# A change to a kernel

A Trainium2 kernel in raw Bass. Each change is traced through the code before it is run; then its result is given, and at the end why.

## The inputs

The reference program's inputs, by name, type and shape:

~~~text
dense_ctx: float32 [2048, 16]
ids: int32 [2048, 16]
tbl_0: float32 [1000, 256]
tbl_1: float32 [1250, 256]
tbl_2: float32 [1000, 256]
tbl_3: float32 [12500, 256]
tbl_4: float32 [1000, 256]
tbl_5: float32 [1250, 256]
tbl_6: float32 [1250, 256]
tbl_7: float32 [12500, 256]
tbl_8: float32 [1000, 256]
tbl_9: float32 [12500, 256]
tbl_10: float32 [12500, 256]
tbl_11: float32 [12500, 256]
tbl_12: float32 [1250, 256]
tbl_13: float32 [1250, 256]
tbl_14: float32 [12500, 256]
tbl_15: float32 [1250, 256]
W_top1: float32 [64, 512]
b_top1: float32 [512]
W_top2: float32 [512, 256]
b_top2: float32 [256]
W_top3: float32 [256, 1]
L0_rec_Ws: float32 [3, 16, 256]
L0_rec_bs: float32 [3, 16]
~~~

## The kernel

This version passes the check below.

~~~python
from contextlib import ExitStack
import numpy as np
import concourse.bass as bass
from concourse import mybir
F32 = mybir.dt.float32
I32 = mybir.dt.int32
U32 = mybir.dt.uint32
ALU = mybir.AluOpType
ACT = mybir.ActivationFunctionType
P = 128
NF = 16
E = 256
HALVES = 2
NL = 3
NQ = 4
QF = NF // NQ
GROUPS = 4
GR = P // GROUPS
BANK = 512
BLOCK = QF * QF * P
UNITS = ((1, 0), (2, 0), (2, 1), (3, 0), (3, 1), (3, 2))
NU = len(UNITS)
PARTS = ("u0", "u1", "u2", "sq", "u3", "u4", "u5", "i0", "i1")
PAIRS = (("u0", "u1"), ("u2", "sq"), ("u3", "u4"), ("u5",), ("i0", "i1"))
LAST_PARTS = ("u0", "u1", "u2", "sq", "u3", "i0", "u4", "i1", "u5")
LAST_PAIRS = (("u0", "u1"), ("u2", "sq"), ("u3", "u4"), ("i0", "i1"), ("u5",))
NPARTS, NPAIRS = len(PARTS), len(PAIRS)
TILES = NQ * HALVES
TBANK = {(0, 0): 2, (0, 1): 2, (1, 0): 2, (1, 1): 0, (2, 0): 1, (2, 1): 2, (3, 0): 0, (3, 1): 1}
TFORMER = {(0, 0): (2, 1), (0, 1): (0, 0), (1, 0): (0, 1), (1, 1): (3, 0),
           (2, 0): (3, 1), (2, 1): (1, 0), (3, 0): (1, 1), (3, 1): (2, 0)}
FIRST_TBANK = TBANK | {(0, 0): 0, (0, 1): 1}
FIRST_TFORMER = {(1, 1): (0, 0), (2, 0): (0, 1), (2, 1): (1, 0), (3, 0): (1, 1), (3, 1): (2, 0)}
FIRST_READ = (1, 0)
WARM = {"first": 28, "second": 22, "last": 14, "tail": 10, "end": 8}
PROD_RING = 3
INTRA = 6
VECTOR_INNER = (1,)
PIECES = 2
OP = NF // PIECES
SLICES = 4
TURN = ("feat", "mlp_a", "mlp_b", "yt", "mlp_c")
MLP_SLOTS = ("mlp_a", "mlp_b", "mlp_c")
MLP_GROUP = 4
MLP_STEPS = 7
TAIL_GROUPS = (3, 1)
LAST_OP = 4
TAIL_MOVERS = (("scalar",) * 4 + ("vector",) * 3,
               ("scalar", "vector", "scalar", "vector", "scalar", "vector", "scalar"))
TAIL_ORDER = tuple((0, i) for i in range(6)) + tuple((1, i) for i in range(4)) + ((0, 6), (1, 4), (1, 5), (1, 6))
VECTOR_SUMS = {(2, 2): 8, (1, 1): 7, (1, 2): 8}
def build(nc, tables, ids, w0t, w12t, bias0, bias12, dense, w1, b1, w2, b2, w3,
          identity, sel0, fold, y_out):
    NB = ids.shape[1] // NF
    H1, H2 = w1.shape[1], w2.shape[2]
    M1, M2 = H1 // P, H2 // P
    KH = w1.shape[0]
    ND = dense.shape[0]
    NT = NB // MLP_GROUP - 1
    LAST = NB - 1
    MC = MLP_GROUP * P
    with ExitStack() as ctx:
        def sb(name, shape, dt=F32):
            return ctx.enter_context(nc.sbuf_tensor(name, shape, dt))
        def ps(name, shape):
            return ctx.enter_context(nc.psum_tensor(name, shape, F32))
        def sem(name):
            return ctx.enter_context(nc.semaphore(name))
        x_rows = sb("x_rows", [P, 2, NF, E])
        xt = sb("xt", [P, 2, HALVES, NF, P])
        sq = sb("sq", [P, HALVES, NF * P])
        prod = sb("prod", [P, PROD_RING, HALVES, BLOCK])
        intra = sb("intra", [P, 2, HALVES, 2, INTRA * P])
        relu0 = sb("relu0", [P, 2, BANK])
        zs_sb = sb("zs_sb", [P, P])
        yt_sb = sb("yt_sb", [P, QF, P])
        z_all = sb("z_all", [P, 2, NL, NF])
        y_last = sb("y_last", [P, QF, GROUPS, 2, LAST_OP])
        outer = sb("outer", [P, PIECES, OP, NF * NF])
        feat = sb("feat", [KH, NB * P])
        h1 = sb("h1", [P, M1, MC])
        h2 = sb("h2", [P, M2, MC])
        y_row = sb("y_row", [1, MC])
        zeros = sb("zeros", [P, NF * NF])
        ids_sb = sb("ids_sb", [P, NB * NF], I32)
        w0_sb = sb("w0_sb", [P, HALVES, 2, GR])
        w12_sb = sb("w12_sb", [P, HALVES, GR])
        bias0_sb = sb("bias0_sb", [P, 1])
        bias12_sb = sb("bias12_sb", [P, 2, NF])
        ident = sb("ident", [P, P])
        sel0_sb = sb("sel0_sb", [P, 3, GR])
        fold_sb = sb("fold_sb", [P, NF])
        w1_sb = sb("w1_sb", [KH, H1])
        b1_sb = sb("b1_sb", [P, M1])
        w2_sb = sb("w2_sb", [P, M1, H2])
        b2_sb = sb("b2_sb", [P, M2])
        w3_sb = sb("w3_sb", [P, M2])
        t_ps = ps("t_ps", [P, 3, QF, P])
        z_ps = ps("z_ps", [P, 2, BANK])
        y_ps = ps("y_ps", [P, QF, GROUPS, 2, NF])
        turn_ps = ps("turn_ps", [P, BANK])
        zs_ps = ps("zs_ps", [P, BANK])
        ident_loaded = sem("ident_loaded")
        setup_loaded = sem("setup_loaded")
        ids_first = sem("ids_first")
        ids_loaded = sem("ids_loaded")
        mlp_loaded = sem("mlp_loaded")
        gathered = [[sem(f"gathered{par}{q}") for q in range(NQ)] for par in range(2)]
        transposed = sem("transposed")
        copied = sem("copied")
        squared = sem("squared")
        multiplied = sem("multiplied")
        pool_multiplied = sem("pool_multiplied")
        intra_first = sem("intra_first")
        intra_done = sem("intra_done")
        intra_shared = sem("intra_shared")
        contracted = sem("contracted")
        rectified = sem("rectified")
        summed = sem("summed")
        zs_moved = sem("zs_moved")
        folded = sem("folded")
        z0_moved = sem("z0_moved")
        z_ready = sem("z_ready")
        y_turned = sem("y_turned")
        outer_done = sem("outer_done")
        y_copied = sem("y_copied")
        pool_outer = sem("pool_outer")
        sliced = sem("sliced")
        zeroed = sem("zeroed")
        vector_summed = sem("vector_summed")
        vector_moved = sem("vector_moved")
        turn_ready = sem("turn_ready")
        turn_moved = sem("turn_moved")
        tail_ready = sem("tail_ready")
        tail_moved = sem("tail_moved")
        stored = sem("stored")
        SETUP_LOADS = 6
        MLP_LOADS = 6
        GATHER = 16 * QF
        block = ctx.enter_context(nc.Block())
        def tile(b, q, half):
            return TILES * b + HALVES * q + half
        def pairs_of(b):
            return LAST_PAIRS if b == LAST else PAIRS
        def part(b, name):
            return NPARTS * b + (LAST_PARTS if b == LAST else PARTS).index(name)
        def tbank(b, q, half):
            return (FIRST_TBANK if b == 0 else TBANK)[q, half]
        def copies(b, q, half):
            return tile(b, q, 1 - half if (b, q) == (0, FIRST_READ[0]) else half) + 1
        def weights_of(names):
            return 1 if "sq" in names else 3 - len(names) if len(names) == 1 else 0
        def pair_no(b, k):
            return NPAIRS * b + k
        def product(b, u, half):
            return HALVES * (NU * b + u) + half
        def last_unit():
            return x_rows[:, (LAST - 1) % 2, :, :].rearrange("p (h f) e -> p h (f e)", h=HALVES)
        def unit_part(m):
            return part(m // NU, f"u{m % NU}")
        def vector_sums(b, layer):
            return VECTOR_SUMS.get((NB - b, layer), 0)
        def z_count(b, layer):
            n = 2 * NF * b + NF * layer
            return n - vector_count(b, layer)
        def vector_count(b, layer):
            return sum(n for (back, at), n in VECTOR_SUMS.items() if (NB - back, at) <= (b, layer))
        def slices(b, layer):
            return SLICES if (b, layer) < (LAST - 1, 2) else 0
        def op(b):
            return LAST_OP if b == LAST else OP
        def vector_channels(b):
            return NF - LAST_OP if b == LAST else NF
        def piece(b, layer, o):
            return 2 * PIECES * b + vector_channels(b) // op(b) * (layer - 1) + o // op(b)
        def mlp_slot(frame, kind):
            t, at = divmod(frame - MLP_GROUP - 1, MLP_GROUP)
            s = MLP_SLOTS.index(kind)
            if t < 0 or frame > LAST:
                return None
            if kind == "mlp_c":
                done = t if frame == LAST else t - 1
                return (done, M1 + M2, range(M2)) if done >= 0 and (at == 0 or frame == LAST) else None
            if at < 2:
                return t, 2 * at + s, range(1)
            if frame == LAST:
                return t, M1 + s, range(M1)
            return t, M1 + at - 2, range(M1 // 2 * s, M1 // 2 * (s + 1))
        def ends_step(frame, kind):
            at = mlp_slot(frame, kind)
            return at is not None and at[2].stop in (1, M2 if at[1] == M1 + M2 else M1)
        def has_turn(frame, kind):
            if kind == "feat":
                return 0 <= frame - 2 < NB
            if kind in MLP_SLOTS:
                return ends_step(frame, kind)
            return frame < NB
        def turn(frame, kind):
            before = sum(has_turn(f, k) for f in range(frame) for k in TURN)
            return before + sum(has_turn(frame, k) for k in TURN[:TURN.index(kind)])
        def mlp_turn(t, i):
            for frame in range(NB):
                for kind in MLP_SLOTS:
                    if ends_step(frame, kind) and mlp_slot(frame, kind)[:2] == (t, i):
                        return turn(frame, kind)
        def tail_moves(g, i, engine):
            return sum(TAIL_MOVERS[at][step] == engine for at, step in TAIL_ORDER[:TAIL_ORDER.index((g, i))])
        def wait_tail_moved(waiter, g, i):
            engine = TAIL_MOVERS[g][i]
            moved = {"scalar": tail_moved, "vector": vector_moved}[engine]
            waiter.wait_ge(moved, tail_moves(g, i, engine) + 1)
        def tail_bank(g, i):
            lo, hi = tail_columns(g)
            n = hi - lo
            if i == M1 + M2:
                at = 0 if g == 0 else MC - n
                return t_ps[0:1, 2 if g == 0 else 0, :, :].rearrange("p f s -> p (f s)")[:, at:at + n]
            if g == 0 and i < 3:
                return t_ps[:, i, :, :].rearrange("p f s -> p (f s)")[:, 0:n]
            if g == 0:
                return (z_ps[:, 0, 0:n], z_ps[:, 1, 0:n], zs_ps[:, 0:n])[i - 3]
            if i < 2:
                return t_ps[:, i, :, :].rearrange("p f s -> p (f s)")[:, 0:n]
            return (z_ps[:, 0, 0:n], z_ps[:, 1, 0:n], zs_ps[:, 0:n], turn_ps[:, 0:n])[i - 2]
        def tail_columns(g):
            first = sum(TAIL_GROUPS[:g]) * P
            return first, first + TAIL_GROUPS[g] * P
        @block.sync
        def _(sp):
            sp.dma_start(ids_sb[:, 0:NF], ids[:, 0:NF]).then_inc(ids_first, 16)
            sp.dma_start(ident[:, :], identity).then_inc(ident_loaded, 16)
            sp.wait_ge(gathered[0][0], GATHER)
            sp.dma_start(ids_sb[:, NF:], ids[:, NF:]).then_inc(ids_loaded, 16)
            sp.dma_start(w0_sb[:, :, :, :], w0t).then_inc(setup_loaded, 16)
            sp.dma_start(bias0_sb[:, :], bias0).then_inc(setup_loaded, 16)
            sp.dma_start(sel0_sb[:, :, :], sel0).then_inc(setup_loaded, 16)
            sp.dma_start(w12_sb[:, :, :], w12t).then_inc(setup_loaded, 16)
            sp.dma_start(bias12_sb[:, :, :], bias12).then_inc(setup_loaded, 16)
            sp.dma_start(fold_sb[:, :], fold).then_inc(setup_loaded, 16)
            sp.wait_ge(gathered[0][NQ - 1], GATHER)
            sp.dma_start(feat[KH - ND:KH, :], dense).then_inc(mlp_loaded, 16)
            sp.dma_start(w1_sb[:, :], w1).then_inc(mlp_loaded, 16)
            sp.dma_start(b1_sb[:, :], b1).then_inc(mlp_loaded, 16)
            sp.dma_start(w2_sb[:, :, :], w2).then_inc(mlp_loaded, 16)
            sp.dma_start(b2_sb[:, :], b2).then_inc(mlp_loaded, 16)
            sp.dma_start(w3_sb[:, :], w3).then_inc(mlp_loaded, 16)
            for t in range(NT):
                sp.wait_ge(turn_moved, mlp_turn(t, MLP_STEPS - 1) + 1)
                sp.dma_start(y_out[:, t * MC:(t + 1) * MC], y_row[:, :]).then_inc(stored, 16)
            for g in range(len(TAIL_GROUPS)):
                lo, hi = tail_columns(g)
                wait_tail_moved(sp, g, MLP_STEPS - 1)
                sp.dma_start(y_out[:, NT * MC + lo:NT * MC + hi], y_row[:, lo:hi]).then_inc(stored, 16)
            sp.wait_ge(stored, 16 * (NT + len(TAIL_GROUPS)))
        @block.gpsimd
        def _(pool):
            def gather(b, first, last):
                if not b < NB:
                    return
                par = b % 2
                for f in range(first, last):
                    if b >= 2 and (f == first or f % QF == 0):
                        pool.wait_ge(transposed, tile(b - 2, f // QF, 1) + 1)
                    pool.indirect_dma_start(
                        out=x_rows[:, par, f, :], out_offset=None, in_=tables[f],
                        in_offset=bass.IndirectOffsetOnAxis(ap=ids_sb[:, NF * b + f:NF * b + f + 1].bitcast(U32), axis=0),
                    ).then_inc(gathered[par][f // QF], 16)
            def inner_pairs(b, pair, apart):
                pool.wait_ge(copied, tile(b, 2 * pair + 1, 1) + 1)
                pool.wait_ge(contracted, part(b - 1, f"i{pair}") + 1)
                x = xt[:, b % 2, :, 2 * pair * QF:(2 * pair + 2) * QF, :].rearrange("p h (q i) s -> p h q (i s)", i=QF)
                q = 1 if pair == 0 and b in VECTOR_INNER else 0
                for d in apart:
                    at = sum(QF - nearer for nearer in range(1, d)) * P
                    n = (QF - d) * P
                    pool.tensor_tensor(intra[:, pair, :, q:, at:at + n], x[:, :, q:, 0:n],
                                       x[:, :, q:, d * P:d * P + n], ALU.mult).then_inc(intra_done, 1)
            def multiply_last_unit(half):
                q, r = UNITS[NU - 1]
                pool.wait_ge(copied, tile(LAST, q, half) + 1)
                pool.wait_ge(transposed, tile(LAST - 1, NQ - 1, 1) + 1)
                pool.tensor_tensor(
                    last_unit()[:, half, :].rearrange("p (f g s) -> p f g s", f=QF, g=QF),
                    xt[:, LAST % 2, half, q * QF:(q + 1) * QF, :].unsqueeze(2).to_broadcast([P, QF, QF, P]),
                    xt[:, LAST % 2, half, r * QF:(r + 1) * QF, :].unsqueeze(1).to_broadcast([P, QF, QF, P]),
                    ALU.mult).then_inc(pool_multiplied, 1)
            def outer_last(layer):
                if layer == 1:
                    pool.wait_ge(y_copied, 1)
                    pool.wait_ge(z0_moved, NB)
                pool.wait_ge(z_ready, z_count(LAST, layer - 1))
                pool.wait_ge(vector_summed, vector_count(LAST, layer - 1))
                o = NF - LAST_OP
                y = y_last[:, :, :, layer - 1, :].rearrange("p f c o -> p o (f c)")
                pool.tensor_tensor(
                    outer[:, o // OP, o % OP:o % OP + LAST_OP, :].rearrange("p o (f g) -> p o f g", f=NF),
                    y.unsqueeze(3).to_broadcast([P, LAST_OP, NF, NF]),
                    z_all[:, LAST % 2, layer - 1, :].unsqueeze(1).unsqueeze(1).to_broadcast([P, LAST_OP, NF, NF]),
                    ALU.mult).then_inc(pool_outer, 1)
            pool.wait_ge(ids_first, 16)
            gather(0, 0, NF)
            pool.wait_ge(ids_loaded, 16)
            gather(1, 0, NF)
            gather(2, 0, QF)
            for b in range(1, NB):
                inner_pairs(b, 0, (1,))
                gather(b + 1, QF, 2 * QF)
                inner_pairs(b, 0, (2, 3))
                gather(b + 1, 2 * QF, 3 * QF)
                inner_pairs(b, 1, (1,))
                gather(b + 1, 3 * QF, NF)
                inner_pairs(b, 1, (2, 3))
                gather(b + 2, 0, QF)
            multiply_last_unit(0)
            multiply_last_unit(1)
            outer_last(1)
            outer_last(2)
        @block.vector
        def _(dve):
            def multiply(b, u):
                q, r = UNITS[u]
                par = b % 2
                m = NU * b + u
                for half in range(HALVES):
                    if (b, q, half) == (0, *FIRST_READ):
                        dve.wait_ge(transposed, tile(b, q, half) + 1)
                    else:
                        dve.wait_ge(copied, copies(b, q, half))
                    if half == 0 and m >= PROD_RING:
                        dve.wait_ge(contracted, unit_part(m - PROD_RING) + 1)
                    dve.tensor_tensor(
                        prod[:, m % PROD_RING, half, :].rearrange("p (f g s) -> p f g s", f=QF, g=QF),
                        t_ps[:, tbank(b, q, half), :, :].unsqueeze(2).to_broadcast([P, QF, QF, P]),
                        xt[:, par, half, r * QF:(r + 1) * QF, :].unsqueeze(1).to_broadcast([P, QF, QF, P]),
                        ALU.mult).then_inc(multiplied, 1)
            def inner_pairs_first(q):
                dve.wait_ge(copied, tile(0, q, 1) + 1)
                x = xt[:, 0, :, q * QF:(q + 1) * QF, :].rearrange("p h i s -> p h (i s)")
                at = 0
                for d in (1, 2, 3):
                    n = (QF - d) * P
                    dve.tensor_tensor(intra[:, q // 2, :, q % 2, at:at + n], x[:, :, 0:n], x[:, :, d * P:d * P + n],
                                      ALU.mult).then_inc(intra_first, 1)
                    at += n
            def inner_pairs_shared(b):
                if b not in VECTOR_INNER:
                    return
                dve.wait_ge(copied, tile(b, 0, 1) + 1)
                dve.wait_ge(contracted, part(b - 1, "i0") + 1)
                x = xt[:, b % 2, :, 0:QF, :].rearrange("p h i s -> p h (i s)")
                at = 0
                for d in (1, 2, 3):
                    n = (QF - d) * P
                    dve.tensor_tensor(intra[:, 0, :, 0, at:at + n], x[:, :, 0:n], x[:, :, d * P:d * P + n],
                                      ALU.mult).then_inc(intra_shared, 1)
                    at += n
            def outer_piece(b, layer, o):
                if not 0 <= b < NB:
                    return
                n = op(b)
                m = NF - slices(b, layer)
                if m < NF:
                    dve.wait_ge(sliced, SLICES * (2 * b + layer))
                else:
                    if layer == 1:
                        dve.wait_ge(z0_moved, b + 1)
                        dve.wait_ge(y_turned, b + 1)
                        if b == LAST:
                            dve.wait_ge(y_copied, 1)
                    dve.wait_ge(z_ready, z_count(b, layer - 1))
                    dve.wait_ge(vector_summed, vector_count(b, layer - 1))
                y = y_ps[:, :, :, layer - 1, o:o + n].rearrange("p f c o -> p o (f c)")
                dve.tensor_tensor(
                    outer[:, o // OP, o % OP:o % OP + n, :].rearrange("p o (f g) -> p o f g", f=NF)[:, :, :, 0:m],
                    y.unsqueeze(3).to_broadcast([P, n, NF, m]),
                    z_all[:, b % 2, layer - 1, 0:m].unsqueeze(1).unsqueeze(1).to_broadcast([P, n, NF, m]),
                    ALU.mult).then_inc(outer_done, 1)
            def outer_pieces(b, layer):
                for o in range(0, vector_channels(b), op(b)):
                    outer_piece(b, layer, o)
            def vector_sum(b, layer, first, last):
                dve.wait_ge(zeroed, 1)
                for o in range(first, last):
                    if o < vector_channels(b):
                        dve.wait_ge(outer_done, piece(b, layer, o) + 1)
                    else:
                        dve.wait_ge(pool_outer, layer)
                    dve.scalar_tensor_tensor(
                        outer[:, o // OP, o % OP, :], outer[:, o // OP, o % OP, :],
                        bias12_sb[:, layer - 1, o:o + 1], zeros[:, :], ALU.add, ALU.max,
                        accum_out=z_all[:, b % 2, layer, o:o + 1]).then_inc(vector_summed, 1)
            def tail_vector_move(g, i):
                lo, hi = tail_columns(g)
                src = tail_bank(g, i)
                dve.wait_ge(tail_ready, TAIL_ORDER.index((g, i)) + 1)
                if i == M1 + M2:
                    dve.wait_ge(stored, 16 * NT)
                    dve.tensor_copy(y_row[:, lo:hi], src).then_inc(vector_moved, 1)
                    return
                out, bias = (h1[:, i, lo:hi], b1_sb[:, i:i + 1]) if i < M1 else (h2[:, i - M1, lo:hi], b2_sb[:, i - M1:i - M1 + 1])
                dve.tensor_scalar(out, src, bias, 0.0, ALU.add, ALU.max).then_inc(vector_moved, 1)
            dve.memset(zeros[:, :], 0.0).then_inc(zeroed, 1)
            for frame in range(LAST):
                b = frame
                if b == 0:
                    inner_pairs_first(0)
                multiply(b, 0)
                if b == 0:
                    inner_pairs_first(1)
                multiply(b, 1)
                multiply(b, 2)
                if b == 0:
                    inner_pairs_first(2)
                outer_pieces(b - 1, 1)
                multiply(b, 3)
                multiply(b, 4)
                multiply(b, 5)
                if b == 0:
                    inner_pairs_first(3)
                inner_pairs_shared(b)
                outer_pieces(b - 1, 2)
            multiply(LAST, 0)
            multiply(LAST, 1)
            multiply(LAST, 2)
            multiply(LAST, 3)
            outer_pieces(LAST - 1, 1)
            multiply(LAST, 4)
            outer_pieces(LAST - 1, 2)
            vector_sum(LAST - 1, 2, 8, 16)
            outer_pieces(LAST, 1)
            vector_sum(LAST, 1, 9, 16)
            outer_pieces(LAST, 2)
            vector_sum(LAST, 2, 8, 16)
            tail_vector_move(0, 4)
            tail_vector_move(0, 5)
            tail_vector_move(1, 1)
            tail_vector_move(1, 3)
            tail_vector_move(0, 6)
            tail_vector_move(1, 5)
        @block.scalar
        def _(act):
            def copy_tile(b, q, half):
                if not b < NB:
                    return
                act.wait_ge(transposed, tile(b, q, half) + 1)
                if (b, q, half) == (0, *FIRST_READ):
                    act.wait_ge(multiplied, product(b, 0, half) + 1)
                if (q, half) == (0, 0) and b >= 2:
                    act.wait_ge(multiplied, product(b - 1, 0, 0))
                    act.wait_ge(turn_ready, turn(b - 2, "yt") + 1)
                    if b == 2:
                        act.wait_ge(intra_first, 3 * NQ)
                    else:
                        act.wait_ge(intra_done, INTRA * (b - 2))
                    if b - 2 in VECTOR_INNER:
                        act.wait_ge(intra_shared, 3 * (VECTOR_INNER.index(b - 2) + 1))
                act.activation(xt[:, b % 2, half, q * QF:(q + 1) * QF, :], t_ps[:, tbank(b, q, half), :, :],
                               ACT.Copy).then_inc(copied, 1)
            def square(b, half):
                if half == 0:
                    act.wait_ge(copied, tile(b, 3, 1) + 1)
                    if b > 0:
                        act.wait_ge(contracted, part(b - 1, "sq") + 1)
                act.activation(sq[:, half, :], xt[:, b % 2, half, :, :].rearrange("p f s -> p (f s)"),
                               ACT.Square).then_inc(squared, 1)
            def rectify(b, k):
                if not 0 <= b < NB:
                    return
                m = pair_no(b, k)
                act.wait_ge(contracted, part(b, pairs_of(b)[k][-1]) + 1)
                if m >= 2:
                    act.wait_ge(summed, m - 1)
                n = INTRA * 2 // GROUPS * P if pairs_of(b)[k][0] == "i0" else BANK
                act.activation(relu0[:, m % 2, 0:n], z_ps[:, m % 2, 0:n], ACT.Relu,
                               bias=bias0_sb[:, :]).then_inc(rectified, 1)
            def move_zs(b):
                if not 0 <= b < NB:
                    return
                act.wait_ge(summed, pair_no(b, NPAIRS - 1) + 1)
                act.activation(zs_sb[:, :], zs_ps[:, 0:P], ACT.Copy).then_inc(zs_moved, 1)
            def move_z0(b):
                if not 0 <= b < NB:
                    return
                act.wait_ge(folded, b + 1)
                act.activation(z_all[:, b % 2, 0, :], zs_ps[:, P:P + NF], ACT.Copy).then_inc(z0_moved, 1)
            def move_yt(b):
                if not b < NB:
                    return
                act.wait_ge(turn_ready, turn(b, "yt") + 1)
                act.activation(yt_sb[:, :, :].rearrange("p f s -> p (f s)"), turn_ps[:, :],
                               ACT.Copy).then_inc(turn_moved, 1)
            def slice_outer(b, layer):
                if b < 0 or slices(b, layer) == 0:
                    return
                if layer == 1:
                    act.wait_ge(z0_moved, b + 1)
                    act.wait_ge(y_turned, b + 1)
                if layer == 2 or b > 0:
                    act.wait_ge(z_ready, z_count(b, layer - 1))
                y = y_ps[:, :, :, layer - 1, :].rearrange("p f c o -> p o (f c)")
                out = outer[:, :, :, :].rearrange("p k i (f g) -> p (k i) f g", f=NF)
                for g in range(NF - SLICES, NF):
                    act.activation(out[:, :, :, g], y, ACT.Copy,
                                   scale=z_all[:, b % 2, layer - 1, g:g + 1]).then_inc(sliced, 1)
            def sum_outer(b, layer, first, last):
                if not 0 <= b < NB:
                    return
                for o in range(first, min(last, NF - vector_sums(b, layer))):
                    if o == first or o % op(b) == 0:
                        act.wait_ge(outer_done, piece(b, layer, o) + 1)
                    act.activation(outer[:, o // OP, o % OP, :], outer[:, o // OP, o % OP, :], ACT.Relu,
                                   bias=bias12_sb[:, layer - 1, o:o + 1],
                                   accum_out=z_all[:, b % 2, layer, o:o + 1]).then_inc(z_ready, 1)
            def move_feat(b):
                if not 0 <= b < NB:
                    return
                act.wait_ge(turn_ready, turn(b + 2, "feat") + 1)
                act.activation(feat[0:NL * NF, b * P:(b + 1) * P], turn_ps[0:NL * NF, 0:P],
                               ACT.Copy).then_inc(turn_moved, 1)
            def copy_y_last():
                act.wait_ge(y_turned, NB)
                act.activation(y_last[:, :, :, :, :], y_ps[:, :, :, :, NF - LAST_OP:NF], ACT.Copy).then_inc(y_copied, 1)
            def mlp_move(t, i):
                act.wait_ge(turn_ready, mlp_turn(t, i) + 1)
                if t == 0 and i == 0:
                    act.wait_ge(mlp_loaded, 16 * MLP_LOADS)
                if i < M1:
                    act.activation(h1[:, i, :], turn_ps[:, :], ACT.Relu,
                                   bias=b1_sb[:, i:i + 1]).then_inc(turn_moved, 1)
                elif i < M1 + M2:
                    act.activation(h2[:, i - M1, :], turn_ps[:, :], ACT.Relu,
                                   bias=b2_sb[:, i - M1:i - M1 + 1]).then_inc(turn_moved, 1)
                else:
                    if t > 0:
                        act.wait_ge(stored, 16 * t)
                    act.activation(y_row[:, :], turn_ps[0:1, :], ACT.Copy).then_inc(turn_moved, 1)
            def tail_move(g, i):
                lo, hi = tail_columns(g)
                src = tail_bank(g, i)
                act.wait_ge(tail_ready, TAIL_ORDER.index((g, i)) + 1)
                if i < M1:
                    act.activation(h1[:, i, lo:hi], src, ACT.Relu,
                                   bias=b1_sb[:, i:i + 1]).then_inc(tail_moved, 1)
                elif i < M1 + M2:
                    act.activation(h2[:, i - M1, lo:hi], src, ACT.Relu,
                                   bias=b2_sb[:, i - M1:i - M1 + 1]).then_inc(tail_moved, 1)
                else:
                    act.activation(y_row[:, lo:hi], src, ACT.Copy).then_inc(tail_moved, 1)
            def mlp_in(frame, kind):
                if ends_step(frame, kind):
                    mlp_move(*mlp_slot(frame, kind)[:2])
            for q, half in ((0, 0), (0, 1), (1, 1), (1, 0), (2, 0)):
                copy_tile(0, q, half)
            act.wait_ge(setup_loaded, 16 * SETUP_LOADS)
            for frame in range(LAST):
                b = frame
                sum_outer(b - 2, 2, OP // 2, OP)
                copy_tile(b, 2, 1)
                rectify(b - 1, 4)
                sum_outer(b - 2, 2, OP, OP + OP // 2)
                move_zs(b - 1)
                sum_outer(b - 2, 2, OP + OP // 2, NF)
                move_z0(b - 1)
                copy_tile(b, 3, 0)
                slice_outer(b - 1, 1)
                copy_tile(b, 3, 1)
                rectify(b, 0)
                move_feat(b - 2)
                square(b, 0)
                square(b, 1)
                mlp_in(frame, "mlp_a")
                sum_outer(b - 1, 1, 0, OP // 2)
                copy_tile(b + 1, 0, 0)
                sum_outer(b - 1, 1, OP // 2, OP)
                mlp_in(frame, "mlp_b")
                sum_outer(b - 1, 1, OP, OP + OP // 2)
                sum_outer(b - 1, 1, OP + OP // 2, NF)
                copy_tile(b + 1, 0, 1)
                slice_outer(b - 1, 2)
                rectify(b, 1)
                rectify(b, 2)
                copy_tile(b + 1, 1, 0)
                copy_tile(b + 1, 1, 1)
                move_yt(b)
                sum_outer(b - 1, 2, 0, OP // 2)
                rectify(b, 3)
                mlp_in(frame, "mlp_c")
                copy_tile(b + 1, 2, 0)
            sum_outer(LAST - 2, 2, 4, 8)
            copy_tile(LAST, 2, 1)
            sum_outer(LAST - 2, 2, 8, 12)
            rectify(LAST - 1, 4)
            sum_outer(LAST - 2, 2, 12, 16)
            copy_tile(LAST, 3, 0)
            move_zs(LAST - 1)
            move_feat(LAST - 2)
            rectify(LAST, 0)
            copy_tile(LAST, 3, 1)
            move_z0(LAST - 1)
            square(LAST, 0)
            square(LAST, 1)
            slice_outer(LAST - 1, 1)
            mlp_in(LAST, "mlp_a")
            rectify(LAST, 1)
            sum_outer(LAST - 1, 1, 0, 4)
            sum_outer(LAST - 1, 1, 4, 8)
            sum_outer(LAST - 1, 1, 8, 12)
            sum_outer(LAST - 1, 1, 12, 16)
            mlp_in(LAST, "mlp_b")
            rectify(LAST, 2)
            rectify(LAST, 3)
            sum_outer(LAST - 1, 2, 0, 4)
            rectify(LAST, 4)
            move_yt(LAST)
            move_zs(LAST)
            sum_outer(LAST - 1, 2, 4, 8)
            copy_y_last()
            move_z0(LAST)
            mlp_in(LAST, "mlp_c")
            move_feat(LAST - 1)
            sum_outer(LAST, 1, 0, 2)
            sum_outer(LAST, 1, 2, 4)
            sum_outer(LAST, 1, 4, 6)
            sum_outer(LAST, 1, 6, 8)
            tail_move(0, 0)
            sum_outer(LAST, 1, 8, 10)
            tail_move(0, 1)
            tail_move(0, 2)
            tail_move(0, 3)
            sum_outer(LAST, 2, 0, 2)
            sum_outer(LAST, 2, 2, 4)
            sum_outer(LAST, 2, 4, 6)
            sum_outer(LAST, 2, 6, 8)
            move_feat(LAST)
            tail_move(1, 0)
            tail_move(1, 2)
            tail_move(1, 4)
            tail_move(1, 6)
        @block.tensor
        def _(pe):
            def transpose_tile(b, q, half):
                if not b < NB:
                    return
                par = b % 2
                if half == 0:
                    pe.wait_ge(gathered[par][q], GATHER * (b // 2 + 1))
                fq, fhalf = FIRST_TFORMER.get((q, half), (NQ, 0)) if b == 0 else TFORMER[q, half]
                fb = b if (fq, fhalf) < (q, half) else b - 1
                if fb >= 0:
                    pe.wait_ge(copied, copies(fb, fq, fhalf))
                    if fq > 0:
                        pe.wait_ge(multiplied, product(fb, UNITS.index((fq, fq - 1)), fhalf) + 1)
                for i in range(QF):
                    mm = pe.transpose(t_ps[:, tbank(b, q, half), i, :],
                                      x_rows[:, par, q * QF + i, half * P:(half + 1) * P], ident[:, :])
                mm.then_inc(transposed, 1)
            def contract(b, name):
                if not 0 <= b < NB:
                    return
                pairs = pairs_of(b)
                k = next(i for i, names in enumerate(pairs) if name in names)
                slot = pairs[k].index(name)
                m = pair_no(b, k)
                if slot == 0 and m >= 2:
                    pe.wait_ge(rectified, m - 1)
                if name[0] == "i":
                    pair = int(name[1])
                    if b == 0:
                        pe.wait_ge(intra_first, 3 * 2 * (pair + 1))
                    else:
                        pe.wait_ge(intra_done, INTRA * (b - 1) + 3 * (pair + 1))
                    if pair == 0 and b in VECTOR_INNER:
                        pe.wait_ge(intra_shared, 3 * (VECTOR_INNER.index(b) + 1))
                    src = intra[:, pair, :, :, :].rearrange("p h q n -> p h (q n)")
                elif name == "sq":
                    pe.wait_ge(squared, HALVES * (b + 1))
                    src = sq
                elif (b, name) == (LAST, f"u{NU - 1}"):
                    pe.wait_ge(pool_multiplied, 1)
                    src = last_unit()
                else:
                    u = int(name[1])
                    pe.wait_ge(multiplied, product(b, u, 1) + 1)
                    src = prod[:, (NU * b + u) % PROD_RING, :, :]
                n = src.shape[2] // GROUPS
                for half in range(HALVES):
                    if half == 1 and (b, name) == (LAST, f"u{NU - 1}"):
                        pe.wait_ge(pool_multiplied, HALVES)
                    for j in range(GROUPS):
                        mm = pe.matmul(z_ps[j * GR:(j + 1) * GR, m % 2, 0:n], w0_sb[:, half, slot, :],
                                       src[:, half, j * n:(j + 1) * n],
                                       start=(slot == 0 and half == 0),
                                       stop=(slot == len(pairs[k]) - 1 and half == HALVES - 1))
                mm.then_inc(contracted, 1)
            def sum_pairs(b, k):
                if not 0 <= b < NB:
                    return
                m = pair_no(b, k)
                pe.wait_ge(rectified, m + 1)
                if k == 0 and b > 0:
                    pe.wait_ge(z0_moved, b)
                n = INTRA * 2 // GROUPS if pairs_of(b)[k][0] == "i0" else GROUPS
                for c in range(n):
                    mm = pe.matmul(zs_ps[c * GR:(c + 1) * GR, 0:P], sel0_sb[:, weights_of(pairs_of(b)[k]), :],
                                   relu0[:, m % 2, c * P:(c + 1) * P],
                                   start=(k == 0), stop=(k == NPAIRS - 1), skip_group_check=True)
                mm.then_inc(summed, 1)
            def fold_z0(b):
                if not 0 <= b < NB:
                    return
                pe.wait_ge(zs_moved, b + 1)
                pe.matmul(zs_ps[:, P:P + NF], zs_sb[:, :], fold_sb[:, :], start=True, stop=True).then_inc(folded, 1)
            def form_yt(b):
                if not b < NB:
                    return
                pe.wait_ge(turn_moved, turn(b, "yt"))
                pe.wait_ge(copied, tile(b, 3, 1) + 1)
                for half in range(HALVES):
                    for c in range(GROUPS):
                        mm = pe.matmul(turn_ps[c * GR:(c + 1) * GR, :], w12_sb[:, half, :],
                                       xt[:, b % 2, half, c * QF:(c + 1) * QF, :],
                                       start=(half == 0), stop=(half == HALVES - 1))
                mm.then_inc(turn_ready, 1)
            def turn_y(b):
                if not 0 <= b < NB:
                    return
                pe.wait_ge(turn_moved, turn(b, "yt") + 1)
                if b > 0:
                    pe.wait_ge(outer_done, piece(b - 1, 2, NF - 1) + 1)
                for f in range(QF):
                    mm = pe.transpose(y_ps[:, f, :, :, :].rearrange("p c l o -> p (c l o)"), yt_sb[:, f, :],
                                      ident[:, :])
                mm.then_inc(y_turned, 1)
            def form_feat(b):
                if not 0 <= b < NB:
                    return
                pe.wait_ge(turn_moved, turn(b + 2, "feat"))
                pe.wait_ge(z_ready, z_count(b, 2))
                if vector_sums(b, 2) > 0:
                    pe.wait_ge(vector_summed, vector_count(b, 2))
                pe.transpose(turn_ps[0:NL * NF, 0:P], z_all[:, b % 2, :, :].rearrange("p l o -> p (l o)"),
                             ident[:, :]).then_inc(turn_ready, 1)
            def mlp(t, i, ks):
                pe.wait_ge(turn_moved, mlp_turn(t, i))
                if t == 0 and i == 0:
                    pe.wait_ge(mlp_loaded, 16 * MLP_LOADS)
                if i < M1:
                    mm = pe.matmul(turn_ps[:, :], w1_sb[:, i * P:(i + 1) * P], feat[:, t * MC:(t + 1) * MC],
                                   start=True, stop=True)
                elif i < M1 + M2:
                    for k in ks:
                        mm = pe.matmul(turn_ps[:, :], w2_sb[:, k, (i - M1) * P:(i - M1 + 1) * P], h1[:, k, :],
                                       start=(k == 0), stop=(k == M1 - 1))
                else:
                    for k in range(M2):
                        mm = pe.matmul(turn_ps[0:1, :], w3_sb[:, k:k + 1], h2[:, k, :],
                                       start=(k == 0), stop=(k == M2 - 1))
                if i in (M1, M1 + 1) and ks.stop < M1:
                    return
                mm.then_inc(turn_ready, 1)
            def tail_h1(g, i):
                lo, hi = tail_columns(g)
                if i == 0:
                    pe.wait_ge(turn_moved, turn(LAST + 1 + g, "feat") + 1)
                if g == 0 and i == 0:
                    pe.wait_ge(multiplied, product(LAST, NU - 1, 0))
                    pe.wait_ge(rectified, pair_no(LAST, NPAIRS - 1) + 1)
                if g == 1 and i == M1 - 1:
                    wait_tail_moved(pe, 0, M1)
                pe.matmul(tail_bank(g, i), w1_sb[:, i * P:(i + 1) * P], feat[:, NT * MC + lo:NT * MC + hi],
                          start=True, stop=True).then_inc(tail_ready, 1)
            def tail_h2(g, k):
                lo, hi = tail_columns(g)
                wait_tail_moved(pe, g, k)
                if k == 0:
                    if g == 0:
                        pe.wait_ge(z0_moved, LAST + 1)
                    else:
                        wait_tail_moved(pe, 0, M1 + 1)
                for m in range(M2):
                    mm = pe.matmul(tail_bank(g, M1 + m), w2_sb[:, k, m * P:(m + 1) * P], h1[:, k, lo:hi],
                                   start=(k == 0), stop=(k == M1 - 1))
                    if k == M1 - 1:
                        mm.then_inc(tail_ready, 1)
            def tail_y(g):
                lo, hi = tail_columns(g)
                for k in range(M2):
                    wait_tail_moved(pe, g, M1 + k)
                    mm = pe.matmul(tail_bank(g, M1 + M2), w3_sb[:, k:k + 1], h2[:, k, lo:hi],
                                   start=(k == 0), stop=(k == M2 - 1))
                mm.then_inc(tail_ready, 1)
            def mlp_in(frame, kind):
                at = mlp_slot(frame, kind)
                if at is not None:
                    mlp(*at)
            def keep_warm(when):
                out = t_ps[:, 0, 0, :] if when == "last" else turn_ps[:, 0:P] if when == "end" else zs_ps[:, 0:P]
                for _ in range(WARM[when]):
                    pe.transpose(out, ident[:, :], ident[:, :])
            pe.wait_ge(ident_loaded, 16)
            keep_warm("first")
            transpose_tile(0, 0, 0)
            transpose_tile(0, 0, 1)
            keep_warm("second")
            transpose_tile(0, 1, 0)
            transpose_tile(0, 1, 1)
            transpose_tile(0, 2, 0)
            pe.wait_ge(setup_loaded, 16 * SETUP_LOADS)
            for frame in range(LAST):
                b = frame
                transpose_tile(b, 2, 1)
                contract(b - 1, "i1")
                contract(b, "u0")
                sum_pairs(b - 1, 4)
                transpose_tile(b, 3, 0)
                turn_y(b - 1)
                fold_z0(b - 1)
                contract(b, "u1")
                form_feat(b - 2)
                transpose_tile(b, 3, 1)
                contract(b, "u2")
                mlp_in(frame, "mlp_a")
                transpose_tile(b + 1, 0, 0)
                mlp_in(frame, "mlp_b")
                contract(b, "sq")
                transpose_tile(b + 1, 0, 1)
                contract(b, "u3")
                form_yt(b)
                contract(b, "u4")
                transpose_tile(b + 1, 1, 0)
                transpose_tile(b + 1, 1, 1)
                sum_pairs(b, 0)
                sum_pairs(b, 1)
                contract(b, "u5")
                contract(b, "i0")
                mlp_in(frame, "mlp_c")
                transpose_tile(b + 1, 2, 0)
                sum_pairs(b, 2)
                sum_pairs(b, 3)
            turn_y(LAST - 1)
            transpose_tile(LAST, 2, 1)
            transpose_tile(LAST, 3, 0)
            contract(LAST - 1, "i1")
            contract(LAST, "u0")
            sum_pairs(LAST - 1, 4)
            contract(LAST, "u1")
            form_feat(LAST - 2)
            fold_z0(LAST - 1)
            transpose_tile(LAST, 3, 1)
            mlp_in(LAST, "mlp_a")
            contract(LAST, "u2")
            contract(LAST, "sq")
            contract(LAST, "u3")
            contract(LAST, "i0")
            mlp_in(LAST, "mlp_b")
            sum_pairs(LAST, 0)
            sum_pairs(LAST, 1)
            contract(LAST, "u4")
            contract(LAST, "i1")
            contract(LAST, "u5")
            sum_pairs(LAST, 2)
            form_yt(LAST)
            sum_pairs(LAST, 3)
            keep_warm("last")
            sum_pairs(LAST, 4)
            fold_z0(LAST)
            turn_y(LAST)
            mlp_in(LAST, "mlp_c")
            form_feat(LAST - 1)
            keep_warm("tail")
            tail_h1(0, 0)
            tail_h1(0, 1)
            tail_h1(0, 2)
            tail_h1(0, 3)
            tail_h2(0, 0)
            tail_h2(0, 1)
            tail_h2(0, 2)
            tail_h2(0, 3)
            keep_warm("end")
            form_feat(LAST)
            tail_h1(1, 0)
            tail_h1(1, 1)
            tail_h1(1, 2)
            tail_h1(1, 3)
            tail_y(0)
            tail_h2(1, 0)
            tail_h2(1, 1)
            tail_h2(1, 2)
            tail_h2(1, 3)
            tail_y(1)
def kernel(**inputs):
    import concourse.bacc as bacc
    from concourse.bass_utils import run_bass_kernel_spmd as run
    a = {k: np.asarray(v) for k, v in inputs.items()}
    n = a["ids"].shape[0]
    nb = n // P
    ws = a["L0_rec_Ws"]
    bs = a["L0_rec_bs"]
    kh = a["W_top1"].shape[0]
    w0t = np.zeros((P, HALVES, 2, 2, NF), np.float32)
    bias0 = np.zeros((GROUPS, 2, NF), np.float32)
    bias0[:] = bs[0]
    bias12 = np.zeros((P, 2, NF), np.float32)
    bias12[:] = bs[1:]
    sel0 = np.zeros((GROUPS, 2, NF, 3, GR), np.float32)
    fold = np.zeros((GROUPS, 2, NF, NF), np.float32)
    for u in range(2):
        w0t[:, :, u, u, :] = ws[0].T.reshape(HALVES, P, NF).transpose(1, 0, 2)
    for o in range(NF):
        sel0[:, 0, o, :, o] = 2.0
        sel0[:, 1, o, 0, o] = 2.0
        sel0[:, 1, o, 1, o] = 1.0
        fold[:, 0, o, o] = 1.0
    arrays = {f"tbl_{f}": a[f"tbl_{f}"] for f in range(NF)}
    arrays |= {
        "ids": a["ids"].reshape(nb, P, NF).transpose(1, 0, 2).reshape(P, nb * NF),
        "w0t": w0t.reshape(P, HALVES, 2, GR),
        "w12t": ws[1:].transpose(2, 0, 1).reshape(HALVES, P, GR).transpose(1, 0, 2),
        "bias0": bias0.reshape(P, 1),
        "bias12": bias12,
        "dense": a["dense_ctx"].T,
        "w1": a["W_top1"],
        "b1": a["b_top1"].reshape(-1, P).T,
        "w2": a["W_top2"].reshape(-1, P, a["W_top2"].shape[1]).transpose(1, 0, 2),
        "b2": a["b_top2"].reshape(-1, P).T,
        "w3": a["W_top3"].reshape(-1, P).T,
        "identity": np.eye(P, dtype=np.float32),
        "sel0": sel0.reshape(P, 3, GR),
        "fold": fold.reshape(P, NF),
    }
    arrays = {k: np.ascontiguousarray(v) for k, v in arrays.items()}
    nc = bacc.Bacc("TRN2", target_bir_lowering=False, num_devices=1)
    args = [nc.dram_tensor(f"in_{k}", v.shape, mybir.dt.from_np(v.dtype), kind="ExternalInput").ap()
            for k, v in arrays.items()]
    out = nc.dram_tensor("out_y", (1, n), F32, kind="ExternalOutput").ap()
    build(nc, args[:NF], *args[NF:], out)
    r = run(nc, [{f"in_{k}": v for k, v in arrays.items()}], core_ids=[0])
    return r.results[0]["out_y"].reshape(n, 1)
~~~

## The check

Each version is built for the chip and then run in the instruction-level simulator with its race detector on. The run must end, and the outputs must be finite and agree with the reference within bounds. A version can fail by a data race, a semaphore race, a deadlock, NaN or inf, wrong values, a read of memory that it has not written, or a refusal by the build. The simulator fills memory that was never written with NaN and refuses most reads of bytes that still belong to an earlier tile.

## Change 1, to the kernel above

~~~diff
--- before.py
+++ after.py
@@ -32,7 +32,7 @@
 FIRST_TBANK = TBANK | {(0, 0): 0, (0, 1): 1}
 FIRST_TFORMER = {(1, 1): (0, 0), (2, 0): (0, 1), (2, 1): (1, 0), (3, 0): (1, 1), (3, 1): (2, 0)}
 FIRST_READ = (1, 0)
-WARM = {"first": 28, "second": 22, "last": 14, "tail": 10, "end": 8}
+WARM = {"first": 28, "second": 22, "last": 4, "tail": 10, "end": 8}
 PROD_RING = 3
 INTRA = 6
 VECTOR_INNER = (1,)
@@ -47,8 +47,8 @@
 LAST_OP = 4
 TAIL_MOVERS = (("scalar",) * 4 + ("vector",) * 3,
                ("scalar", "vector", "scalar", "vector", "scalar", "vector", "scalar"))
-TAIL_ORDER = tuple((0, i) for i in range(6)) + tuple((1, i) for i in range(4)) + ((0, 6), (1, 4), (1, 5), (1, 6))
-VECTOR_SUMS = {(2, 2): 8, (1, 1): 7, (1, 2): 8}
+TAIL_ORDER = tuple((0, i) for i in range(6)) + tuple((1, i) for i in range(4)) + ((1, 4), (1, 5), (0, 6), (1, 6))
+VECTOR_SUMS = {(2, 2): 8, (1, 1): 7, (1, 2): 7}
 def build(nc, tables, ids, w0t, w12t, bias0, bias12, dense, w1, b1, w2, b2, w3,
           identity, sel0, fold, y_out):
     NB = ids.shape[1] // NF
@@ -248,10 +248,9 @@
                 sp.wait_ge(turn_moved, mlp_turn(t, MLP_STEPS - 1) + 1)
                 sp.dma_start(y_out[:, t * MC:(t + 1) * MC], y_row[:, :]).then_inc(stored, 16)
             for g in range(len(TAIL_GROUPS)):
-                lo, hi = tail_columns(g)
                 wait_tail_moved(sp, g, MLP_STEPS - 1)
-                sp.dma_start(y_out[:, NT * MC + lo:NT * MC + hi], y_row[:, lo:hi]).then_inc(stored, 16)
-            sp.wait_ge(stored, 16 * (NT + len(TAIL_GROUPS)))
+            sp.dma_start(y_out[:, NT * MC:], y_row[:, :]).then_inc(stored, 16)
+            sp.wait_ge(stored, 16 * (NT + 1))
         @block.gpsimd
         def _(pool):
             def gather(b, first, last):
@@ -430,13 +429,13 @@
             outer_pieces(LAST, 1)
             vector_sum(LAST, 1, 9, 16)
             outer_pieces(LAST, 2)
-            vector_sum(LAST, 2, 8, 16)
+            vector_sum(LAST, 2, 9, 16)
             tail_vector_move(0, 4)
             tail_vector_move(0, 5)
             tail_vector_move(1, 1)
             tail_vector_move(1, 3)
+            tail_vector_move(1, 5)
             tail_vector_move(0, 6)
-            tail_vector_move(1, 5)
         @block.scalar
         def _(act):
             def copy_tile(b, q, half):
@@ -545,6 +544,7 @@
                     act.activation(h2[:, i - M1, lo:hi], src, ACT.Relu,
                                    bias=b2_sb[:, i - M1:i - M1 + 1]).then_inc(tail_moved, 1)
                 else:
+                    act.wait_ge(stored, 16 * NT)
                     act.activation(y_row[:, lo:hi], src, ACT.Copy).then_inc(tail_moved, 1)
             def mlp_in(frame, kind):
                 if ends_step(frame, kind):
@@ -609,13 +609,13 @@
             mlp_in(LAST, "mlp_b")
             rectify(LAST, 2)
             rectify(LAST, 3)
+            rectify(LAST, 4)
             sum_outer(LAST - 1, 2, 0, 4)
-            rectify(LAST, 4)
+            move_zs(LAST)
             move_yt(LAST)
-            move_zs(LAST)
-            sum_outer(LAST - 1, 2, 4, 8)
             copy_y_last()
             move_z0(LAST)
+            sum_outer(LAST - 1, 2, 4, 8)
             mlp_in(LAST, "mlp_c")
             move_feat(LAST - 1)
             sum_outer(LAST, 1, 0, 2)
@@ -631,6 +631,7 @@
             sum_outer(LAST, 2, 2, 4)
             sum_outer(LAST, 2, 4, 6)
             sum_outer(LAST, 2, 6, 8)
+            sum_outer(LAST, 2, 8, 10)
             move_feat(LAST)
             tail_move(1, 0)
             tail_move(1, 2)
@@ -859,10 +860,10 @@
             contract(LAST, "i1")
             contract(LAST, "u5")
             sum_pairs(LAST, 2)
+            sum_pairs(LAST, 3)
             form_yt(LAST)
-            sum_pairs(LAST, 3)
+            sum_pairs(LAST, 4)
             keep_warm("last")
-            sum_pairs(LAST, 4)
             fold_z0(LAST)
             turn_y(LAST)
             mlp_in(LAST, "mlp_c")
@@ -882,11 +883,11 @@
             tail_h1(1, 1)
             tail_h1(1, 2)
             tail_h1(1, 3)
-            tail_y(0)
             tail_h2(1, 0)
             tail_h2(1, 1)
             tail_h2(1, 2)
             tail_h2(1, 3)
+            tail_y(0)
             tail_y(1)
 def kernel(**inputs):
     import concourse.bacc as bacc
~~~

### Trace

1. Hunks in order.
- `WARM["last"]` goes from 14 to 4: PE warm-up transposes into t_ps bank 0.
- `TAIL_ORDER`: (0,6) moves behind (1,4) and (1,5). `VECTOR_SUMS[(1,2)]` goes from 8 to 7.
- SP: two tail stores of y_row become one; the final `stored` count is 16*(NT+1).
- DVE: `vector_sum(LAST, 2, 9, 16)`; `tail_vector_move(1, 5)` now precedes (0,6).
- ACT `tail_move`: a wait on `stored` is added before the y_row write.
- ACT last frame: `rectify(LAST, 4)` and `move_zs(LAST)` move up; `sum_outer(LAST - 1, 2, 4, 8)` moves behind `move_z0(LAST)`.
- ACT: `sum_outer(LAST, 2, 8, 10)` is added.
- PE: `sum_pairs(LAST, 3)` precedes form_yt; `sum_pairs(LAST, 4)` precedes the warm-up.
- PE: `tail_y(0)` moves behind `tail_h2(1, 3)`.

2. Warm-up. Does `t_ps[:, 0, 0, :]` still have a reader? Bank 0 last holds tile (3,0) of LAST, read by ACT copy and by DVE multiply(LAST, 3) and multiply(LAST, 4). PE earlier ran `contract(LAST, "u4")`, which waits `multiplied` at product(LAST, 4, 1)+1. The copy is covered too: u5 comes from `multiply_last_unit`, which waits `copied` for q = 3. Nobody reads the bank any more, and fewer transposes change only timing.

3. TAIL_ORDER against PE issue. PE emits (0,0..3), then (0,4),(0,5) at k = 3, (1,0..3), (1,4),(1,5), (0,6), (1,6). The tuple has the same order, so `tail_ready` targets are 11 for (1,4), 12 for (1,5), 13 for (0,6) and 14 for (1,6). Vector's sequence in the tuple is (0,4),(0,5),(1,1),(1,3),(1,5),(0,6), counts 1 to 6; DVE issues exactly that. Scalar's is (0,0..3),(1,0),(1,2),(1,4),(1,6), counts 1 to 8; ACT issues that.

4. Banks of the moved tail_y(0).
- (0,6) writes t_ps bank 2, last read by mover (0,2); `tail_h2(0, 2)` waited for that. Group 1 uses banks 0 and 1, z_ps 0 and 1, zs_ps and turn_ps, so bank 2 stays free.
- (1,4) goes to zs_ps: `wait_tail_moved(pe, 0, M1 + 1)` at k = 0 covers mover (0,5).
- (1,5) goes to turn_ps, whose last reader move_feat(LAST) is covered by the `turn_moved` wait in `tail_h1(1, 0)`.
- (1,6) goes to bank 0, cleared by mover (1,0), waited for in `tail_h2(1, 0)`.
- While DVE reads bank 2 for (0,6), PE writes bank 0 for (1,6). The Trainium skill's PSUM page puts collisions per bank and quadrant; these banks differ.

5. Can the tail hang? `tail_h2(1, 1)` and `tail_h2(1, 3)` need vector counts 3 and 4, which DVE reaches before (1,5). `tail_y(0)` needs (0,4),(0,5), counts 1 and 2. `tail_y(1)` needs (1,4), scalar 7, and (1,5), vector 5, neither behind (0,6). The chain runs forward.

6. y_row. DVE writes columns 0:384 at (0,6), ACT writes 384:512 at (1,6). Store NT-1 may still be reading the row: both writers wait `stored` at 16*NT. SP then waits `vector_moved` 6 and `tail_moved` 8 before its one store, so it reads a complete row. `y_out[:, NT * MC:]` holds (NB - 4*NT)*128 = 512 columns, equal to y_row's [1, 512]. Could the 16*NT wait be met by the last store's increments? That store is issued only after both writers finish, and earlier stores are serialised by `act.wait_ge(stored, 16 * t)`, so no mixing of in-flight counts. The final value 16*(NT+1) equals NT+1 stores.

7. Sum split for (LAST, 2). ACT's limit is 16 - 7 = 9: the calls cover 0..7, and the new one gives range(8, min(10, 9)) = {8}. DVE takes 9..15. Every channel is written once. For o = 8, `o == first` waits piece(LAST, 2, 8)+1, with piece = 4*LAST + 3 + 2, the third LAST_OP piece. DVE channels 9..11 wait that same piece; 12..15 wait `pool_outer` 2. Totals: vector_count(LAST, 2) = 8+7+7 = 22, matching 8+7+7 DVE increments; z_count is 32*LAST + 32 - 22, matching ACT. form_feat(LAST) waits both. vector_count(LAST, 1) stays 15.

8. ACT reorder: does rectify(LAST, 4) now wait on something behind it? It needs `contracted` for u5 and `summed` through pair 2. PE issues u5 and then sum_pairs(LAST, 2); u5's wait is on rectify(LAST, 2), already past on ACT. `multiply_last_unit` itself waits on `copied` and `transposed`, and the `contracted` waits ahead of it on Pool are for parts of LAST-1 and earlier, which PE issues before u5. It overwrites relu0 of pair 2, whose read that `summed` wait covers.

9. move_zs(LAST) before move_yt(LAST). It needs sum_pairs(LAST, 4), behind form_yt on PE. form_yt waits `turn_moved` at turn(LAST, "yt"), reached after ACT's mlp_b move, already issued; it does not need move_yt(LAST). sum_pairs 3 and 4 need rectify 3 and 4, both earlier on ACT. Then fold_z0 needs zs_moved, and turn_y needs move_yt plus outer_done of (LAST-1, 2).

10. The dangerous shift: copy_y_last waits `y_turned` NB before sum_outer(LAST-1, 2, 4..7). turn_y(LAST) needs DVE's outer_pieces(LAST-1, 2), which waits z_count(LAST-1, 1): layer-1 sums, finished earlier on ACT. slices(LAST-1, 2) is 0, so no `sliced` wait arises. DVE's outer_pieces(LAST, 1) and Pool's outer_last wait z_count(LAST, 0) = 32*LAST - 8, which includes the delayed channels 4..7; ACT issues these after move_z0 with only an outer_done wait. No cycle, and channels 4..7 of `outer` stay protected by that same count.

11. Memory in this stretch. move_z0(LAST) writes z_all at parity LAST%2, whose old reader form_feat(LAST-2) was passed by move_feat(LAST-2); the delayed sums write the other parity. zs_ps: fold_z0's start clears bank bits only after sum_pairs(LAST, 4) closed the group, and the zs_moved wait separates ACT's read from it. y_ps: turn_y waits DVE's last reads, and DVE's next reads wait `y_copied`, so ACT's copy does not meet them. yt_sb's old reader turn_y(LAST-1) precedes form_yt(LAST) on PE, where matmuls complete in program order.

12. Operands: every added instruction is a shape already legal for its engine, and the added wait is on an existing semaphore. Forecast: the version passes. The riskiest access is ACT's y_row write against the store still reading the row, closed by `act.wait_ge(stored, 16 * NT)`; the riskiest ordering is copy_y_last ahead of the sums, closed by step 10.

Verdict before the run: it passes the check (chance of passing: 95 in 100).

### Result

The version passed the check.

## Why change 1 passed

A near version failed with a data race:

~~~text
RaceCondition: Single-core race (core 0)
WRITE(y_row) without proper synchronization with prior op READ(y_row) that updates stored to 48, but this WRITE only waited on stored >= 32. The prior op is SDMA packets on HWDGE queue of SP (qSPDynamicHW) engines 0 (#17 on engine 0).
Prior Instruction I-74 :  SP DMACopy wait:S[turn_moved]>=51 out=[dt.float32@out_y_set+1024:[[512, 1], [1, 512]]] in=[dt.float32@y_row_set:[[512, 1], [1, 512]]] queue=qSPDynamicHW mode=Copy oob_is_err=True cce_op=AluOpType.bypass single_packet=False ant_dge_precooked=True  update:S[stored]+=16
[cut]
~~~

From that version to this one:

~~~diff
--- before.py
+++ after.py
@@ -545,4 +545,5 @@
                                    bias=b2_sb[:, i - M1:i - M1 + 1]).then_inc(tail_moved, 1)
                 else:
+                    act.wait_ge(stored, 16 * NT)
                     act.activation(y_row[:, lo:hi], src, ACT.Copy).then_inc(tail_moved, 1)
             def mlp_in(frame, kind):
~~~

The change makes one store of the whole `y_row` after both tail writes. The easiest break is the y_row write in `tail_move`: store NT-1, issued by SP from `y_row[:, :]`, may still be reading the row when ACT writes columns for (1,6).

In the passing kernel before the change ACT had no such wait of its own. There `tail_y(0)` and the vector move (0,6), which waits `stored` at `16 * NT`, stood earlier in the orders. The protection was transitive: PE's group-1 `tail_h2` used no wait on (0,6), but (1,5) followed (0,6) on DVE, and `tail_y(1)` waits for (1,5), so (1,6) came after the wait. The change swaps these two DVE moves, so that path is gone.

The near version lacks `act.wait_ge(stored, 16 * NT)`. Its message names a y_row write that waited only on `stored >= 32` while the prior read, SP's store of columns from 1024, raises `stored` to 48. That is NT = 3, and 32 is what ACT's `act.wait_ge(stored, 16 * t)` gave for t = 2. The added line asks for 48. The writing instruction is cut from the message, but it is ACT's (1,6): the DVE write already waits 48, and the only line in which the two versions differ is the wait before ACT's write. The rule is from the message and the code.

The trace in hindsight. The forecast was right, and step 6 decided it: both writers of `y_row` wait `stored` at 16*NT, and SP waits for both movers before its single store. Step 12 named the same line as the riskiest access, and the near version failed there.

Step 7's "the third LAST_OP piece" stands: recounted, o = 8 gives 8 // 4 = 2, the third piece. Step 9's "outer_done of (LAST-1, 2)" also stands. The pass settles the doubts over `copy_y_last` and the moved `tail_y(0)` for the simulator, not for the chip.

To carry over. When reordering moves on one engine, check whether an access elsewhere was protected only through a wait carried by the move that now comes later; here the y_row write needed its own wait on the earlier store.
